# A change to a kernel

A Trainium2 kernel in raw Bass. Each change is traced through the code before it is run; then its result is given, and at the end why.

## The inputs

From the reference program:

~~~python
kernel_name = 'mk_xattn_ffn_d1_seqx_r8_48dec6'
~~~

The reference program's inputs, by name, type and shape:

~~~text
x: float32 [64, 64, 128]
ctx_1024: float32 [64, 64, 128]
L0_xattn_Wq: float32 [128, 128]
L0_xattn_bq: float32 [128]
L0_xattn_Wk: float32 [128, 128]
L0_xattn_bk: float32 [128]
L0_xattn_Wv: float32 [128, 128]
L0_xattn_bv: float32 [128]
L0_xattn_Wo: float32 [128, 128]
L0_xattn_bo: float32 [128]
L0_ffn_gate_w: float32 [8, 128]
L0_ffn_w1: float32 [8, 128, 448]
L0_ffn_w2: float32 [8, 448, 128]
L0_ffn_w3: float32 [8, 128, 448]
~~~

## The kernel

This version passes the check below. Parts that the changes do not touch are left out, as marked.

~~~python
from contextlib import ExitStack
import numpy as np
import concourse.bass as bass
from concourse import mybir
ALU = mybir.AluOpType
ACT = mybir.ActivationFunctionType
F32 = mybir.dt.float32
F32R = mybir.dt.float32r
X = mybir.AxisListType.X
SEQS, SEQ, D = 64, 64, 128
HEADS = 16
HEAD = D // HEADS
EXPERTS, TOPK, FFN = 8, 2, 448
CAP = int(SEQ * TOPK / EXPERTS * 1.25)
EPS = 1e-5
P = 128
TOKENS = SEQS * SEQ
TILES = TOKENS // P
MACROS = TILES // 4
UNITS = TILES // 2
MT = 4 * P
GROUPS = 2
GH = HEADS // GROUPS
PAIRS = GH // 2
SLOTS = EXPERTS * CAP
HALF = SLOTS // 2
ESLOTS = SEQS * CAP
PARTS = 4
PS = ESLOTS // PARTS
CHUNKS = 4
LAST = CHUNKS - 1
REST = FFN - LAST * P
assert 2 * REST == P
EARLY = dict(wk=D, wv=D, bk=1, bq=1, ident=P)
LATE = dict(wq=D, wo=D, bv=1, bo=D, gate=EXPERTS, tri=P, headmask=GH, place=CAP, rank=EXPERTS)
def constants():
    p = np.arange(P)
    return dict(
        ident=np.eye(P, dtype=np.float32),
        tri=((p[:, None] // SEQ == p[None, :] // SEQ) & (p[:, None] <= p[None, :])).astype(np.float32),
        headmask=((p[:, None] % (GH * HEAD)) // HEAD == np.arange(GH)[None, :]).astype(np.float32),
        place=np.tile(np.arange(1, CAP + 1, dtype=np.float32), (P, 1)),
        rank=np.tile(np.arange(EXPERTS, 0, -1, dtype=np.float32), (P, 1)),
    )
def used(eng, semaphore, count):
    if not isinstance(count, int) or count > 0:
        eng.wait_ge(semaphore, count)
def steps(eng, n, stages, drain=None):
    depth = max(lag for lag, _ in stages)
    head = (depth + 3) // 2
    def slot(pair, u):
        for lag, stage in stages:
            parity = (u - lag) % 2
            half = pair + (u - lag - parity) // 2
            if isinstance(pair, int) and not 0 <= 2 * half + parity < n:
                continue
            stage(half, parity)
    for pair in range(min(head, n // 2)):
        slot(pair, 0)
        slot(pair, 1)
    if head < n // 2:
        with eng.Fori(head, n // 2) as pair:
            slot(pair, 0)
            slot(pair, 1)
    for t in range(n, n + depth):
        slot(t // 2, t % 2)
        if drain:
            drain(t - n)
def build(nc, x, ctx_t, early, late, w13, w2, out):
    with ExitStack() as stack:
        sem_names = {}
        def sem(name):
            sem_names[name] = stack.enter_context(nc.semaphore(name))
            return sem_names[name]
        ARENA = 212000
        arena = -(-nc.sbuf_base // 64) * 64
        stack.enter_context(nc.sbuf_tensor("arena", [P, ARENA], mybir.dt.uint8, align_bytes=64))
        top = {}
        def place(region, name, shape, dtype=F32):
            at = top.get(region, region)
            size = 4 * int(np.prod(shape[1:]))
            top[region] = at + size
            assert at + size <= ARENA, (name, at + size - ARENA)
            at += -at % 32
            top[region] = at + size
            return nc.alloc_sbuf_tensor_at(name, shape, dtype, offset=arena + at)
        A = 0
        q_all = place(A, "q_all", [P, TOKENS])
        k_all = place(A, "k_all", [P, TOKENS])
        v_all = place(A, "v_all", [P, TILES, D])
        x_all = place(A, "x_all", [P, TILES, D])
        A2 = 1
        top[A2] = 0
# ... lines 94 to 101 left out
        top[A4] = 0
        h_all = place(A4, "h_all", [P, TILES, D])
        ht_ring = place(A4, "ht_ring", [P, 2, MT])
        logits = place(A4, "logits", [P, TILES, EXPERTS])
        rt = [place(A4, f"route_{i}", [P, TILES, EXPERTS]) for i in range(8)]
        rs = [place(A4, f"route_s{i}", [P, TILES]) for i in range(6)]
        B = 81920
        x1_all = place(B, "x1_all", [P, TILES, D])
        C = B + 16384
        comb_t = place(C, "comb_t", [P, 2, TOKENS])
# ... lines 112 to 119 left out
        DD = C + 32768
# ... lines 121 to 124 left out
        ctx_ring = place(D1, "ctx_ring", [P, 2, MT])
        xn_ring = place(D1, "xn_ring", [P, 2, 4, D])
        xnt_ring = place(D1, "xnt_ring", [P, 2, MT])
        bv_rows = place(D1, "bv_rows", [P, D])
# ... lines 129 to 134 left out
        W = DD + 32768
# ... lines 136 to 141 left out
        K = W + 33792
# ... lines 143 to 164 left out
        ident, wq_sb, wk_sb, wv_sb, wo_sb, gate_sb, bq_sb, bk_sb, bv_sb, bo_sb = (
            cv[n] for n in ("ident", "wq", "wk", "wv", "wo", "gate", "bq", "bk", "bv", "bo"))
        ps = stack.enter_context(nc.psum_tensor("ps", [P, 8, 512], F32))
# ... lines 168 to 176 left out
        s_bop = sem("bo_product")
        s_bo = sem("bo_ready")
# ... lines 179 to 183 left out
        s_xb = sem("residual_ready")
        s_xnt = sem("xnt_product")
        s_xntc = sem("xnt_ready")
        s_kp = sem("k_product")
        s_vp = sem("v_product")
        s_qp = sem("q_product")
        s_k = sem("k_ready")
        s_v = sem("v_ready")
        s_q = sem("q_ready")
# ... lines 193 to 206 left out
        s_pj = sem("out_product")
# ... lines 208 to 243 left out
        s_os = [sem(f"out_stored{u}") for u in range(2)]
        def apart(eng):
            eng.sem_inc(s_apart, 1)
        def slots_at(slots, tile):
            return slots[:, bass.ds(tile * 2 * SLOTS, 2 * SLOTS)]
        def expert_slots(slots, e, part):
            seqs = SEQS // PARTS
            return slots[:, :].rearrange("p (b s) -> p b s", b=SEQS)[
                :, part * seqs:(part + 1) * seqs, bass.ds(e * CAP, CAP)]
        UP, BOTH, DOWN = (0, LAST), 2 * LAST, 2 * LAST + 1
        LOWER, UPPER = slice(0, REST), slice(REST, P)
        block = stack.enter_context(nc.Block())
        @block.sync
        def _(sp):
            x_v = x.rearrange("(t p) d -> p t d", p=P)
            sp.dma_start(early_sb[:, :], early).then_inc(s_early, 16)
            def load_ctx(half, u):
                used(sp, s_vp, 2 * half + u - 1)
                sp.dma_start(ctx_ring[:, u, :], ctx_t[:, bass.ds((2 * half + u) * MT, MT)]).then_inc(s_ctx[u], 16)
            load_ctx(0, 0)
            sp.dma_start(x_all[:, 0:4, :], x_v[:, 0:4, :]).then_inc(s_x[0], 16)
            sp.dma_start(late_sb[:, :], late).then_inc(s_late, 16)
            load_ctx(0, 1)
            for m in range(1, MACROS):
                sp.dma_start(x_all[:, 4 * m:4 * m + 4, :], x_v[:, 4 * m:4 * m + 4, :]).then_inc(s_x[m], 16)
            with sp.Fori(1, MACROS // 2) as half:
                load_ctx(half, 0)
                load_ctx(half, 1)
            def load_weights(half, u):
                used(sp, s_wlo, 2 * (2 * half + u - 1))
                e = 2 * half + u
                sp.dma_start(w13_raw[:, u, :], w13[:, bass.ds(e * 2 * FFN, 2 * FFN)]).then_inc(s_w[u], 16)
                sp.dma_start(w2_raw[:, u, :, :], w2[:, bass.ds(e * CHUNKS, CHUNKS), :]).then_inc(s_w[u], 16)
            load_weights(0, 0)
            load_weights(0, 1)
# ... lines 279 to 282 left out
            def store(half, u):
                m = 2 * half + u
                sp.wait_ge(s_oc, m + 1)
                sp.dma_start(out_v[:, bass.ds(4 * m, 4), :], out_ring[:, u, :, :]).then_inc(s_os[u], 16)
            store(0, 0)
            store(0, 1)
            with sp.Fori(1, MACROS // 2) as half:
                store(half, 0)
                store(half, 1)
            for u in range(2):
                sp.wait_ge(s_os[u], 16 * MACROS // 2)
        @block.gpsimd
        def _(pool):
            g = nc.gpsimd
            g.memset(half_neg[:, :], -0.5).then_inc(s_hneg, 1)
            pool.wait_ge(s_hneg, 1)
            def inverse_std(n, u, taken, ve, done):
                pool.wait_ge(taken, 4 * (n + 1))
                apart(pool)
                g.tensor_scalar(var_eps[:, u, :], meanvar[:, u, :, 1], EPS, None, ALU.add).then_inc(ve, 1)
                pool.wait_ge(ve, n + 1)
                g.tensor_tensor(rstd[:, u, :], var_eps[:, u, :], half_neg[:, :], ALU.pow).then_inc(done, 1)
            def ln1(half, u):
                n = 2 * half + u
                used(pool, s_xn, 4 * (n - 1))
                inverse_std(n, u, s_mv, s_ve, s_rstd)
            def clear_diagonals():
                g.memset(q_diag[:, :, :, :], 0.0).then_inc(s_zero, 1)
                g.memset(v_diag[:, :, :, :, :, :], 0.0).then_inc(s_zero, 1)
                g.memset(onehot[:, :, :, :, :].bitcast(F32), 0.0).then_inc(s_zero, 1)
            def residual(half, u):
                m = 2 * half + u
                if isinstance(m, int) and m == 0:
                    pool.wait_ge(s_bo, 1)
                g.tensor_tensor(x1_all[:, bass.ds(4 * m, 4), :], x_all[:, bass.ds(4 * m, 4), :],
                                bo_sb.unsqueeze(1).to_broadcast([P, 4, D]), ALU.add).then_inc(s_xb, 1)
            ln1(0, 0)
            clear_diagonals()
            ln1(0, 1)
            residual(0, 0)
            residual(0, 1)
            with pool.Fori(1, MACROS // 2) as half:
                ln1(half, 0)
                ln1(half, 1)
                residual(half, 0)
                residual(half, 1)
            def spread_k(half, u):
                s = 2 * half + u
                if isinstance(s, int) and s == 0:
                    pool.wait_ge(s_k, MACROS)
                used(pool, s_sc, s - 1)
                g.tensor_tensor(k_diag[:, u, :, :, :],
                                k_all[:, bass.ds(s * P, P)].rearrange("p (b k) -> p b k", b=2).unsqueeze(2)
                                .to_broadcast([P, 2, GH, SEQ]),
                                cv["headmask"].unsqueeze(1).unsqueeze(3).to_broadcast([P, 2, GH, SEQ]),
                                ALU.mult).then_inc(s_kd, 1)
            def normalise(half, u):
                n = 2 * half + u
                pool.wait_ge(s_rd, n + 1)
                e = probs[:, u, :].rearrange("p (n k) -> p n k", k=SEQ)
                g.tensor_tensor(e, e, rden[:, u, :].unsqueeze(2).to_broadcast([P, 2 * GH, SEQ]),
                                ALU.mult).then_inc(s_pn, 1)
            def keep_meanvar(half, u):
                n = 2 * half + u
                pool.wait_ge(s_mvt, n + 1)
                apart(pool)
                g.tensor_copy(meanvar2[:, bass.ds(n, 1), :], meanvar[:, u, 0:1, :]).then_inc(s_mv2, 1)
            def ln2_rstd(m):
                tiles = slice(4 * m, 4 * m + 4)
                pool.wait_ge(s_mv2, 4 * (m + 1))
                g.tensor_scalar(rstd2[:, tiles], meanvar2[:, tiles, 1], EPS, None, ALU.add).then_inc(s_ve2, 1)
                pool.wait_ge(s_ve2, m + 1)
                g.tensor_tensor(rstd2[:, tiles], rstd2[:, tiles], half_neg[:, :], ALU.pow).then_inc(s_rstd2, 1)
            steps(pool, TILES, [(0, spread_k), (2, normalise), (8, keep_meanvar)], drain=ln2_rstd)
            def split_weights(half, u):
                e = 2 * half + u
                pool.wait_ge(s_w[u], 32 * (half + 1))
                used(pool, s_dn, PARTS * (e - 1))
                apart(pool)
                g.tensor_copy(w13_hi[:, u, :], w13_raw[:, u, :]).then_inc(s_whi, 1)
                g.tensor_copy(w2_hi[:, u, :, :], w2_raw[:, u, :, :]).then_inc(s_whi, 1)
                pool.wait_ge(s_whi, 2 * (e + 1))
                g.tensor_tensor(w13_lo[:, u, :], w13_raw[:, u, :], w13_hi[:, u, :],
                                ALU.subtract).then_inc(s_wlo, 1)
                g.tensor_tensor(w2_lo[:, u, :, :], w2_raw[:, u, :, :], w2_hi[:, u, :, :],
                                ALU.subtract).then_inc(s_wlo, 1)
            split_weights(0, 0)
            split_weights(0, 1)
            def weigh_onehot(half, u):
                n = 2 * half + u
                pool.wait_ge(s_oh, n + 1)
                used(pool, s_ctp, n - 1)
                for b in range(2):
                    rows = slice(b * SEQ, (b + 1) * SEQ)
                    g.tensor_tensor(
                        comb[rows, u, :, :].rearrange("p t (e c) -> p t e c", e=EXPERTS),
                        onehot[rows, u, :, b, :].rearrange("p t (e c) -> p t e c", e=EXPERTS).bitcast(F32),
                        prob[rows, bass.ds(2 * n, 2), :].unsqueeze(3).to_broadcast([SEQ, 2, EXPERTS, CAP]),
                        ALU.mult).then_inc(s_cb, 1)
                    pool.wait_ge(s_cb, 2 * n + b + 1)
            steps(pool, UNITS, [(0, weigh_onehot)])
            with pool.Fori(1, EXPERTS // 2) as half:
                split_weights(half, 0)
                split_weights(half, 1)
        @block.scalar
        def _(act):
            s = nc.scalar
            act.wait_ge(s_early, 16)
            def project_copies(half, u):
                m = 2 * half + u
                act.wait_ge(s_kp, m + 1)
                s.activation(k_all[:, bass.ds(m * MT, MT)], ps[:, 2, :], ACT.Identity,
                             bias=bk_sb).then_inc(s_k, 1)
                act.wait_ge(s_xnt, m + 1)
                used(act, s_qp, m - 1)
                s.copy(xnt_ring[:, u, :], ps[:, 0, :]).then_inc(s_xntc, 1)
                act.wait_ge(s_vp, m + 1)
                s.copy(v_all[:, bass.ds(4 * m, 4), :], ps[:, 3, :].rearrange("p (t d) -> p t d", t=4)
                       ).then_inc(s_v, 1)
            def q_copy(half, u):
                m = 2 * half + u
                act.wait_ge(s_qp, m + 1)
                s.activation(q_all[:, bass.ds(m * MT, MT)], ps[:, 1, :], ACT.Identity,
                             bias=bq_sb).then_inc(s_q, 1)
            steps(act, MACROS, [(0, project_copies), (1, q_copy)])
            def spread_q(half, u):
                n = 2 * half + u
                if isinstance(n, int) and n == 0:
                    act.wait_ge(s_zero, 2)
                    act.wait_ge(s_q, MACROS)
                    act.wait_ge(s_v, MACROS)
                used(act, s_sc, n - 1)
                for g in range(GROUPS):
                    rows = slice(g * SEQ, (g + 1) * SEQ)
                    ins = s.copy(q_diag[rows, u, :, g * SEQ:(g + 1) * SEQ],
                                 q_all[rows, bass.ds(n * P, P)].rearrange("p (b q) -> p b q", b=2))
                ins.then_inc(s_qd, 1)
            def spread_v(half, u):
                n = 2 * half + u
                used(act, s_av, n - 1)
                for b in range(2):
                    src = v_all[b * SEQ:(b + 1) * SEQ, bass.ds(n, 1), :].rearrange(
                        "p o (g c h d) -> p (o g) c h d", g=2 * GROUPS, c=2, h=2)
                    for h in range(2):
                        to = v_diag[h * SEQ:(h + 1) * SEQ, u, b, :, :, :].rearrange("p g c n -> p (g c n)")
                        to = to.rearrange("p (g x) -> p g x", x=64)
                        first = HEAD * h
                        for c in range(2):
                            ins = s.copy(to[:, :, 48 * c + first:48 * c + first + HEAD], src[:, :, c, h, :])
                ins.then_inc(s_vd, 1)
            def exponential(half, u):
                n = 2 * half + u
                act.wait_ge(s_sub, n + 1)
                s.activation(probs[:, u, :], probs[:, u, :], ACT.Exp, scale=HEAD ** -0.5).then_inc(s_exp, 1)
            def probs_copy(half, u):
                n = 2 * half + u
                act.wait_ge(s_pt, n + 1)
                used(act, s_av, n - 1)
                s.copy(probs_t[:, u, :].rearrange("p (b n) -> p b n", b=2), ps[:, 4:6, :]).then_inc(s_ptc, 1)
            def o_copy(half, u):
                n = 2 * half + u
                act.wait_ge(s_av, n + 1)
                used(act, s_pj, n - 1)
                s.copy(ot_ring[:, u, :], ps[:, 6 + u, 0:P]).then_inc(s_otc, 1)
            def h_turn_copy(half, u):
                m = 2 * half + u
                act.wait_ge(s_htp, m + 1)
                used(act, s_lgp, m - 1)
                s.copy(ht_ring[:, u, :], ps[:, u, :]).then_inc(s_ht, 1)
            def h_high(half, u):
                m = 2 * half + u
                act.wait_ge(s_h, 4 * (m + 1))
                s.copy(h_hi[:, bass.ds(4 * m, 4), :], h_all[:, bass.ds(4 * m, 4), :]).then_inc(s_hhi, 1)
            def logits_copy(half, u):
                m = 2 * half + u
                act.wait_ge(s_lgp, m + 1)
                s.copy(logits[:, bass.ds(4 * m, 4), :],
                       ps[:, 2 + u, 0:4 * EXPERTS].rearrange("p (t e) -> p t e", t=4)).then_inc(s_lg, 1)
            def ln2_slot(i):
                if i == 0:
                    act.wait_ge(s_kd, TILES)
                for lag, stage in ((4, logits_copy), (2, h_turn_copy), (1, h_high)):
                    if 0 <= i - lag < MACROS:
                        stage((i - lag) // 2, (i - lag) % 2)
            steps(act, TILES, [(4, probs_copy), (2, exponential), (5, o_copy), (0, spread_q), (3, spread_v)],
                  drain=ln2_slot)
            for i in range(5, MACROS + 4):
                ln2_slot(i)
            act.wait_ge(s_rt, 2)
            s.activation(rt[1][:, :, :], rt[0][:, :, :], ACT.Exp).then_inc(s_rexp, 1)
            def slots_copy(half, u):
                n = 2 * half + u
                for t in range(2):
                    act.wait_ge(s_g[t], n + 1)
                    s.copy(slots_at(slots_hi, 2 * n + t), ps[:, 4 * u + t, 0:2 * SLOTS]).then_inc(s_gc[t], 1)
            def comb_copy(half, u):
                n = 2 * half + u
                act.wait_ge(s_ctp, n + 1)
                s.copy(comb_t[0:HALF, :, bass.ds(n * 2 * P, 2 * P)].rearrange("p h (t n) -> p h t n", t=2),
                       ps[0:HALF, 4 * u:4 * u + 4, 3 * P:4 * P].rearrange("p (h t) n -> p h t n", h=2)
                       ).then_inc(s_ctc, 1)
            steps(act, UNITS, [(0, slots_copy), (1, comb_copy)])
            def high_part(tile, part, c):
                rows = UPPER if c == LAST else slice(0, P)
                act.wait_ge(s_gt, tile * CHUNKS + c + 1)
                if c == 0:
                    used(act, s_dn, tile - 1)
                s.copy(gated_hi[rows, part % 2, c, :], gated[rows, c % 2, :]).then_inc(s_ghi, 1)
            def expert(half, u):
                for part in range(PARTS):
                    tile = (2 * half + u) * PARTS + part
                    for c in range(CHUNKS):
# ... lines 495 to 497 left out
                        if c == LAST:
                            s.activation(silu[UPPER, c % 2, :], ps[LOWER, BOTH, 0:PS], ACT.Silu).then_inc(s_si, 1)
                        else:
                            s.activation(silu[:, c % 2, :], ps[:, UP[0] + c, 0:PS], ACT.Silu).then_inc(s_si, 1)
                        if c > 0:
                            high_part(tile, part, c - 1)
                        elif not isinstance(tile, int) or tile > 0:
                            high_part(tile - 1, (part - 1) % PARTS, LAST)
            expert(0, 0)
# ... lines 507 to 511 left out
            def slot_copy(half, u):
                m = 2 * half + u
                for bank in range(0, 4, 2):
                    act.wait_ge(s_st[bank], m + 1)
                    used(act, s_cm, m - 1)
                    s.copy(slot_rows[0:HALF, u, 4 * bank:4 * bank + 4, :],
                           ps[0:HALF, bank, :].rearrange("p (n d) -> p n d", n=4)).then_inc(s_sr[bank], 1)
            steps(act, MACROS, [(0, slot_copy)])
        @block.vector
        def _(dve):
            v = nc.vector
            def norm_stats(src, n, u, bn, mv):
                for t in range(4):
                    v.bn_stats(stats[:, u, t, :], src[:, bass.ds(4 * n + t, 1), :].rearrange("p t d -> p (t d)")
                               ).then_inc(bn, 1)
                dve.wait_ge(bn, 4 * (n + 1))
                apart(dve)
                for t in range(4):
                    v.bn_aggr(meanvar[:, u, t, :], stats[:, u, t, :]).then_inc(mv, 1)
            def ln1_stats(m):
                u = m % 2
                dve.wait_ge(s_x[m], 16)
                norm_stats(x_all, m, u, s_bn, s_mv)
            def ln1_apply(half, u):
                m = 2 * half + u
                dve.wait_ge(s_rstd, m + 1)
                used(dve, s_xnt, m - 1)
                for t in range(4):
                    v.tensor_scalar(xn_ring[:, u, t, :].unsqueeze(1), x_all[:, bass.ds(4 * m + t, 1), :],
                                    meanvar[:, u, t, 0:1], rstd[:, u, t:t + 1],
                                    ALU.subtract, ALU.mult).then_inc(s_xn, 1)
            for m in range(MACROS + 1):
                if m < MACROS:
                    used(dve, s_xn, 4 * (m - 1))
                    ln1_stats(m)
                if m == 0:
                    dve.wait_ge(s_late, 16)
                    v.tensor_scalar(bv_rows[:, :], cv["tri"], 0.0, bv_sb, ALU.mult, ALU.add).then_inc(s_bvr, 1)
                if m == 1:
                    dve.wait_ge(s_bop, 1)
                    v.tensor_tensor(bo_sb, ps[:, 7, 0:D], bo_sb, ALU.add).then_inc(s_bo, 1)
                if m >= 1:
                    ln1_apply((m - 1) // 2, (m - 1) % 2)
            NB = 2 * GH
            def head_scores(u):
                return ps[:, 2 * u:2 * u + 2, :].rearrange("p b (h k) -> p (b h) k", k=SEQ)
            def maximum(half, u):
                n = 2 * half + u
                dve.wait_ge(s_sc, n + 1)
                v.tensor_reduce(row_max[:, u, :], head_scores(u), X, ALU.max).then_inc(s_mx, 1)
            def shift(half, u):
                n = 2 * half + u
                dve.wait_ge(s_mx, n + 1)
                used(dve, s_pt, n - 1)
                v.tensor_tensor(probs[:, u, :].rearrange("p (n k) -> p n k", k=SEQ), head_scores(u),
                                row_max[:, u, :].unsqueeze(2).to_broadcast([P, NB, SEQ]),
                                ALU.subtract).then_inc(s_sub, 1)
            def denominator(half, u):
                n = 2 * half + u
                dve.wait_ge(s_exp, n + 1)
                v.tensor_reduce(row_sum[:, u, :], probs[:, u, :].rearrange("p (n k) -> p n k", k=SEQ), X,
                                ALU.add).then_inc(s_sum, 1)
                dve.wait_ge(s_sum, n + 1)
                used(dve, s_pn, n - 1)
                v.reciprocal(rden[:, u, :], row_sum[:, u, :]).then_inc(s_rd, 1)
            def add_residual(half, u):
                n = 2 * half + u
                if isinstance(n, int) and n == 0:
                    dve.wait_ge(s_xb, MACROS)
                dve.wait_ge(s_pj, n + 1)
                v.tensor_tensor(x1_all[:, bass.ds(n, 1), :], ps[:, 6 + u, P:P + D].unsqueeze(1),
                                x1_all[:, bass.ds(n, 1), :], ALU.add).then_inc(s_x1, 1)
            def ln2_stats(half, u):
                n = 2 * half + u
                dve.wait_ge(s_x1, n + 1)
                used(dve, s_mvt, n - 1)
                apart(dve)
                v.bn_stats(stats[:, u, 0, :], x1_all[:, bass.ds(n, 1), :].rearrange("p t d -> p (t d)")
                           ).then_inc(s_bn2, 1)
            def ln2_meanvar(half, u):
                n = 2 * half + u
                dve.wait_ge(s_bn2, n + 1)
                used(dve, s_mv2, n - 1)
                apart(dve)
                v.bn_aggr(meanvar[:, u, 0, :], stats[:, u, 0, :]).then_inc(s_mvt, 1)
            def ln2_apply(half, u):
                m = 2 * half + u
                if m == 0:
                    dve.wait_ge(s_qd, TILES)
                dve.wait_ge(s_rstd2, m + 1)
                for t in range(4):
                    tile = bass.ds(4 * m + t, 1)
                    v.tensor_scalar(h_all[:, tile, :], x1_all[:, tile, :],
                                    meanvar2[:, tile, 0], rstd2[:, tile],
                                    ALU.subtract, ALU.mult).then_inc(s_h, 1)
            def h_low(half, u):
                m = 2 * half + u
                dve.wait_ge(s_hhi, m + 1)
                v.tensor_tensor(h_lo[:, bass.ds(4 * m, 4), :], h_all[:, bass.ds(4 * m, 4), :],
                                h_hi[:, bass.ds(4 * m, 4), :].bitcast(F32), ALU.subtract).then_inc(s_hlo, 1)
            def ln2_slot(m):
                if m < MACROS:
                    ln2_apply(m // 2, m % 2)
                if m >= 2:
                    h_low((m - 2) // 2, m % 2)
# ... lines 617 to 620 left out
            done = [0]
            def then(ins):
                done[0] += 1
                ins.then_inc(s_rt, 1)
                dve.wait_ge(s_rt, done[0])
            def wide(a):
                return a[:, :].unsqueeze(2).to_broadcast([P, TILES, EXPERTS])
            rank = cv["rank"].unsqueeze(1).to_broadcast([P, TILES, EXPERTS])
            dve.wait_ge(s_lg, MACROS)
            then(v.tensor_reduce(rs[0][:, :], logits[:, :, :], X, ALU.max))
            then(v.tensor_tensor(rt[0][:, :, :], logits[:, :, :], wide(rs[0]), ALU.subtract))
# ... lines 632 to 635 left out
            def first_largest(values, largest, equal, weighted, best, chosen):
                then(v.tensor_reduce(largest[:, :], values[:, :, :], X, ALU.max))
                then(v.tensor_tensor(equal[:, :, :], values[:, :, :], wide(largest), ALU.is_equal))
                then(v.tensor_tensor(weighted[:, :, :], equal[:, :, :], rank, ALU.mult))
                then(v.tensor_reduce(best[:, :], weighted[:, :, :], X, ALU.max))
                then(v.tensor_tensor(chosen[:, :, :], weighted[:, :, :], wide(best), ALU.is_equal))
# ... lines 642 to 649 left out
            def one_hot(half, u):
# ... lines 651 to 656 left out
                for b in range(2):
                    rows = slice(b * SEQ, (b + 1) * SEQ)
                    ins = v.tensor_tensor(
# ... lines 660 to 662 left out
                        ALU.is_equal)
                ins.then_inc(s_oh, 1)
            def slots_copy(half, u):
                n = 2 * half + u
                for t in range(2):
                    dve.wait_ge(s_g[2 + t], n + 1)
                    v.tensor_copy(slots_at(slots_lo, 2 * n + t), ps[:, 4 * u + 2 + t, 0:2 * SLOTS]
                                  ).then_inc(s_gc[2 + t], 1)
            steps(dve, UNITS, [(0, one_hot), (1, slots_copy)])
            def expert_out_copy(tile, e, part):
                dve.wait_ge(s_dn, tile + 1)
                v.tensor_copy(expert_slots(expert_out, e, part),
                              ps[:, DOWN, 0:PS].rearrange("p (b c) -> p b c", c=CAP)).then_inc(s_eo, 1)
            def low_part(tile, part, c):
                dve.wait_ge(s_ghi, tile * CHUNKS + c + 1)
                if c == 0:
                    used(dve, s_dn, tile - 1)
                rows, low = (UPPER, gated_hi[LOWER, part % 2, c, :]) if c == LAST else \
                    (slice(0, P), gated_lo[:, part % 2, c, :])
                v.tensor_tensor(low, gated[rows, c % 2, :], gated_hi[rows, part % 2, c, :].bitcast(F32),
                                ALU.subtract).then_inc(s_glo, 1)
            def expert(half, u):
                e = 2 * half + u
                for part in range(PARTS):
                    tile = e * PARTS + part
                    for c in range(CHUNKS):
# ... lines 689 to 693 left out
                        used(dve, s_glo, q - 1)
                        rows, bank = (UPPER, BOTH) if c == LAST else (slice(0, P), UP[1] + c)
                        v.tensor_tensor(gated[rows, c % 2, :], ps[rows, bank, 0:PS], silu[rows, c % 2, :],
                                        ALU.mult).then_inc(s_gt, 1)
                        if c > 0:
                            low_part(tile, part, c - 1)
                        elif not isinstance(tile, int) or tile > 0:
                            low_part(tile - 1, (part - 1) % PARTS, LAST)
                    if not isinstance(tile, int) or tile > 0:
                        expert_out_copy(tile - 1, e if part else e - 1, (part - 1) % PARTS)
            for i in range(4):
                dve.wait_ge(s_g[i], UNITS)
# ... lines 706 to 712 left out
            def slot_copy(half, u):
                m = 2 * half + u
                for bank in range(1, 4, 2):
                    dve.wait_ge(s_st[bank], m + 1)
                    used(dve, s_cm, m - 1)
                    v.tensor_copy(slot_rows[0:HALF, u, 4 * bank:4 * bank + 4, :],
                                  ps[0:HALF, bank, :].rearrange("p (n d) -> p n d", n=4)).then_inc(s_sr[bank], 1)
            def add_experts(half, u):
                m = 2 * half + u
                dve.wait_ge(s_cm, m + 1)
                used(dve, s_os[u], 16 * half)
                v.tensor_tensor(out_ring[:, u, :, :], ps[:, 4 + u, :].rearrange("p (t d) -> p t d", t=4),
                                x1_all[:, bass.ds(4 * m, 4), :], ALU.add).then_inc(s_oc, 1)
            steps(dve, MACROS, [(0, slot_copy), (1, add_experts)])
        @block.tensor
        def _(pe):
            mm = nc.tensor.matmul
            turn = nc.tensor.transpose
            pe.wait_ge(s_early, 16)
            def project(half, u):
                m = 2 * half + u
                pe.wait_ge(s_ctx[u], 16 * (half + 1))
                used(pe, s_k, m)
                mm(ps[:, 2, :], wk_sb, ctx_ring[:, u, :], start=True, stop=True).then_inc(s_kp, 1)
                used(pe, s_v, m)
                for t in range(4):
                    ins = mm(ps[:, 3, t * D:(t + 1) * D], ctx_ring[:, u, t * P:(t + 1) * P], wv_sb,
                             start=True, stop=True)
                ins.then_inc(s_vp, 1)
                if isinstance(m, int) and m == 0:
                    pe.wait_ge(s_bvr, 1)
                    mm(ps[:, 7, 0:D], bv_rows[:, :], wo_sb, start=True, stop=True).then_inc(s_bop, 1)
                pe.wait_ge(s_xn, 4 * (m + 1))
                used(pe, s_xntc, m)
                for t in range(4):
                    ins = turn(ps[:, 0, t * P:(t + 1) * P], xn_ring[:, u, t, :], ident)
                ins.then_inc(s_xnt, 1)
            def project_q(half, u):
                m = 2 * half + u
                pe.wait_ge(s_xntc, m + 1)
                used(pe, s_q, m)
                mm(ps[:, 1, :], wq_sb, xnt_ring[:, u, :], start=True, stop=True).then_inc(s_qp, 1)
            steps(pe, MACROS, [(0, project), (1, project_q)])
            def scores(half, u):
                n = 2 * half + u
                if isinstance(n, int) and n == 0:
                    pe.wait_ge(s_q, MACROS)
                    pe.wait_ge(s_v, MACROS)
                pe.wait_ge(s_qd, n + 1)
                pe.wait_ge(s_kd, n + 1)
                used(pe, s_sub, n - 1)
                for b in range(2):
                    ins = mm(ps[:, 2 * u + b, :], q_diag[:, u, b, :], k_diag[:, u, b, :, :], start=True, stop=True)
                ins.then_inc(s_sc, 1)
            def turn_probs(half, u):
                n = 2 * half + u
                pe.wait_ge(s_pn, n + 1)
                used(pe, s_ptc, n)
                for i in range(2 * PAIRS):
                    ins = turn(ps[:, 4 + i // 4, (i % 4) * P:(i % 4 + 1) * P], probs[:, u, i * P:(i + 1) * P], ident)
                ins.then_inc(s_pt, 1)
            def weigh(half, u):
                n = 2 * half + u
                pe.wait_ge(s_vd, n + 1)
                pe.wait_ge(s_ptc, n + 1)
                used(pe, s_x1, n - 1)
                for b in range(2):
                    for g in range(GROUPS):
                        for c in range(PAIRS):
                            rows = 32 * (2 * g + c // 2)
                            src = (b * PAIRS + c) * P + g * SEQ
                            ins = mm(ps[rows:rows + 32, 6 + u, b * SEQ:(b + 1) * SEQ], v_diag[:, u, b, g, c, :],
                                     probs_t[:, u, src:src + SEQ], start=(c % 2 == 0), stop=(c % 2 == 1))
                ins.then_inc(s_av, 1)
            def out_product(half, u):
                n = 2 * half + u
                pe.wait_ge(s_otc, n + 1)
                mm(ps[:, 6 + u, P:P + D], ot_ring[:, u, :], wo_sb, start=True, stop=True).then_inc(s_pj, 1)
            def h_turn(m):
                if m == 0:
                    pe.wait_ge(s_sub, TILES)
                pe.wait_ge(s_h, 4 * (m + 1))
                used(pe, s_ht, m - 1)
                for t in range(4):
                    ins = turn(ps[:, m % 2, t * P:(t + 1) * P], h_all[:, 4 * m + t, :], ident)
                ins.then_inc(s_htp, 1)
            def route(m):
                pe.wait_ge(s_ht, m + 1)
                used(pe, s_lg, m - 1)
                for t in range(4):
                    ins = mm(ps[:, 2 + m % 2, t * EXPERTS:(t + 1) * EXPERTS], ht_ring[:, m % 2, t * P:(t + 1) * P],
                             gate_sb, start=True, stop=True)
                ins.then_inc(s_lgp, 1)
            def ln2_slot(m):
                if m < MACROS:
                    h_turn(m)
                if m >= 2:
                    route(m - 2)
            steps(pe, TILES, [(0, scores), (2, turn_probs), (3, weigh), (4, out_product)], drain=ln2_slot)
            for m in range(4, MACROS + 2):
                ln2_slot(m)
            pe.wait_ge(s_rt, 17)
            mm(ps[:, 5, 0:TILES * EXPERTS], cv["tri"], rt[7][:, :, :], start=True, stop=True).then_inc(s_pos, 1)
            def gather(n, lo):
                u = n % 2
                if lo == 0:
                    pe.wait_ge(s_oh, n + 1)
                if n == 0:
                    pe.wait_ge(s_hlo if lo else s_hhi, MACROS)
                part = h_lo if lo else h_hi
                for t in range(2):
                    used(pe, s_gc[2 * lo + t], n - 1)
                if lo == 0:
                    used(pe, s_ctc, n - 1)
                for t in range(2):
                    mm(ps[:, 4 * u + 2 * lo + t, 0:2 * SLOTS], part[:, 2 * n + t, :], onehot[:, u, t, :, :],
                       start=True, stop=True).then_inc(s_g[2 * lo + t], 1)
            def turn_comb(n):
                u = n % 2
                pe.wait_ge(s_cb, 2 * (n + 1))
                for i in range(4):
                    pe.wait_ge(s_gc[i], n + 1)
                for h in range(2):
                    for t in range(2):
                        ins = turn(ps[0:HALF, 4 * u + 2 * h + t, 3 * P:4 * P],
                                   comb[:, u, t, h * HALF:(h + 1) * HALF], ident)
                ins.then_inc(s_ctp, 1)
            for n in range(UNITS + 1):
                if n < UNITS:
# ... lines 842 to 846 left out
            def up(tile, e, part, u):
                hi, lo = expert_slots(slots_hi, e, part), expert_slots(slots_lo, e, part)
                def products(bank, first, done):
                    to, cols = ps[:, bank, 0:PS], slice(first, first + P)
                    mm(to, w13_lo[:, u, cols], hi, start=True, stop=False)
                    mm(to, w13_hi[:, u, cols], lo, start=False, stop=False)
                    mm(to, w13_hi[:, u, cols], hi, start=False, stop=True).then_inc(done, 1)
                for c in range(LAST):
                    used(pe, s_si, (tile - 1) * CHUNKS + c + 1)
# ... lines 856 to 860 left out
            def down(tile, part, u):
                used(pe, s_eo, tile)
                bank, u2 = ps[:, DOWN, 0:PS], part % 2
                for c in range(LAST):
                    pe.wait_ge(s_ghi, tile * CHUNKS + c + 1)
                    mm(bank, w2_lo[:, u, c, :], gated_hi[:, u2, c, :], start=(c == 0), stop=False)
                    mm(bank, w2_hi[:, u, c, :], gated_hi[:, u2, c, :], start=False, stop=False)
                    pe.wait_ge(s_glo, tile * CHUNKS + c + 1)
# ... lines 869 to 871 left out
                pe.wait_ge(s_glo, (tile + 1) * CHUNKS)
                mm(bank, w2_hi[:, u, LAST, :], gated_hi[:, u2, LAST, :], start=False, stop=True).then_inc(s_dn, 1)
            def expert(half, u):
                e = 2 * half + u
                pe.wait_ge(s_wlo, 2 * (e + 1))
                for part in range(PARTS):
                    tile = e * PARTS + part
                    up(tile, e, part, u)
                    if not isinstance(tile, int) or tile > 0:
                        down(tile - 1, (part - 1) % PARTS, u if part else 1 - u)
# ... lines 882 to 890 left out
            def turn_slots(m):
                for bank in range(4):
                    used(pe, s_sr[bank], m)
                    for i in range(4):
                        ins = turn(ps[0:HALF, bank, i * D:(i + 1) * D],
                                   expert_out[:, (16 * m + 4 * bank + i) * HALF:(16 * m + 4 * bank + i + 1) * HALF], ident)
                    ins.then_inc(s_st[bank], 1)
            def combine(m):
                used(pe, s_oc, m - 1)
                for b in range(8):
                    if b % 2 == 0:
                        pe.wait_ge(s_sr[b // 2], m + 1)
                    rows = slice(b % 2 * SEQ, (b % 2 + 1) * SEQ)
                    for h in range(2):
                        ins = mm(ps[rows, 4 + m % 2, b // 2 * D:(b // 2 + 1) * D],
                                 comb_t[0:HALF, h, m * MT + b * SEQ:m * MT + (b + 1) * SEQ],
                                 slot_rows[0:HALF, m % 2, 2 * b + h, :], start=(h == 0), stop=(h == 1))
                ins.then_inc(s_cm, 1)
            pe.wait_ge(s_eo, EXPERTS * PARTS)
            for m in range(MACROS + 1):
# ... lines 911 to 914 left out
def kernel(**inputs):
# ... lines 916 to 919 left out
    def laid(name):
        return _np.asarray(inputs[name])
# ... lines 922 to 927 left out
    def packed(columns):
        return _np.ascontiguousarray(_np.concatenate([small[n] for n in columns], axis=1))
# ... lines 930 to 941 left out
    args = [nc.dram_tensor(f"in_{n}", a.shape, _mybir.dt.from_np(a.dtype), kind="ExternalInput").ap()
            for n, a in arrays.items()]
    out = nc.dram_tensor("out", (TOKENS, D), _mybir.dt.float32, kind="ExternalOutput").ap()
# ... lines 945 to 948 left out
~~~

## The check

Each version is built for the chip and then run in the instruction-level simulator with its race detector on. The run must end, and the outputs must be finite and agree with the reference within bounds. A version can fail by a data race, a semaphore race, a deadlock, NaN or inf, wrong values, a read of memory that it has not written, or a refusal by the build. The simulator fills memory that was never written with NaN and refuses most reads of bytes that still belong to an earlier tile.

## Change 1, to the kernel above

~~~diff
--- before.py
+++ after.py
@@ -19,6 +19,7 @@
 MACROS = TILES // 4
 UNITS = TILES // 2
 MT = 4 * P
+LED = MACROS - 2
 GROUPS = 2
 GH = HEADS // GROUPS
 PAIRS = GH // 2
@@ -45,7 +46,7 @@
 def used(eng, semaphore, count):
     if not isinstance(count, int) or count > 0:
         eng.wait_ge(semaphore, count)
-def steps(eng, n, stages, drain=None):
+def steps(eng, n, stages, lead=None, drain=None):
     depth = max(lag for lag, _ in stages)
     head = (depth + 3) // 2
     def slot(pair, u):
@@ -56,8 +57,10 @@
                 continue
             stage(half, parity)
     for pair in range(min(head, n // 2)):
-        slot(pair, 0)
-        slot(pair, 1)
+        for u in range(2):
+            if lead:
+                lead(2 * pair + u)
+            slot(pair, u)
     if head < n // 2:
         with eng.Fori(head, n // 2) as pair:
             slot(pair, 0)
@@ -312,24 +315,21 @@
                 g.memset(onehot[:, :, :, :, :].bitcast(F32), 0.0).then_inc(s_zero, 1)
             def residual(half, u):
                 m = 2 * half + u
-                if isinstance(m, int) and m == 0:
-                    pool.wait_ge(s_bo, 1)
                 g.tensor_tensor(x1_all[:, bass.ds(4 * m, 4), :], x_all[:, bass.ds(4 * m, 4), :],
                                 bo_sb.unsqueeze(1).to_broadcast([P, 4, D]), ALU.add).then_inc(s_xb, 1)
             ln1(0, 0)
             clear_diagonals()
             ln1(0, 1)
-            residual(0, 0)
-            residual(0, 1)
+            pool.wait_ge(s_bo, 1)
             with pool.Fori(1, MACROS // 2) as half:
+                residual(half - 1, 0)
+                residual(half - 1, 1)
                 ln1(half, 0)
                 ln1(half, 1)
-                residual(half, 0)
-                residual(half, 1)
             def spread_k(half, u):
                 s = 2 * half + u
-                if isinstance(s, int) and s == 0:
-                    pool.wait_ge(s_k, MACROS)
+                if isinstance(s, int) and s % 4 == 0:
+                    pool.wait_ge(s_k, 1 if s == 0 else MACROS)
                 used(pool, s_sc, s - 1)
                 g.tensor_tensor(k_diag[:, u, :, :, :],
                                 k_all[:, bass.ds(s * P, P)].rearrange("p (b k) -> p b k", b=2).unsqueeze(2)
@@ -353,7 +353,10 @@
                 g.tensor_scalar(rstd2[:, tiles], meanvar2[:, tiles, 1], EPS, None, ALU.add).then_inc(s_ve2, 1)
                 pool.wait_ge(s_ve2, m + 1)
                 g.tensor_tensor(rstd2[:, tiles], rstd2[:, tiles], half_neg[:, :], ALU.pow).then_inc(s_rstd2, 1)
-            steps(pool, TILES, [(0, spread_k), (2, normalise), (8, keep_meanvar)], drain=ln2_rstd)
+            def last_residuals(t):
+                if 2 <= t < 4:
+                    residual(MACROS // 2 - 1, t - 2)
+            steps(pool, TILES, [(0, spread_k), (2, normalise), (8, keep_meanvar)], lead=last_residuals, drain=ln2_rstd)
             def split_weights(half, u):
                 e = 2 * half + u
                 pool.wait_ge(s_w[u], 32 * (half + 1))
@@ -391,26 +394,32 @@
             def project_copies(half, u):
                 m = 2 * half + u
                 act.wait_ge(s_kp, m + 1)
-                s.activation(k_all[:, bass.ds(m * MT, MT)], ps[:, 2, :], ACT.Identity,
+                s.activation(k_all[:, bass.ds(m * MT, MT)], ps[:, 6, :], ACT.Identity,
                              bias=bk_sb).then_inc(s_k, 1)
                 act.wait_ge(s_xnt, m + 1)
                 used(act, s_qp, m - 1)
-                s.copy(xnt_ring[:, u, :], ps[:, 0, :]).then_inc(s_xntc, 1)
+                s.copy(xnt_ring[:, u, :], ps[:, 4, :]).then_inc(s_xntc, 1)
                 act.wait_ge(s_vp, m + 1)
-                s.copy(v_all[:, bass.ds(4 * m, 4), :], ps[:, 3, :].rearrange("p (t d) -> p t d", t=4)
+                s.copy(v_all[:, bass.ds(4 * m, 4), :], ps[:, 7, :].rearrange("p (t d) -> p t d", t=4)
                        ).then_inc(s_v, 1)
             def q_copy(half, u):
                 m = 2 * half + u
                 act.wait_ge(s_qp, m + 1)
-                s.activation(q_all[:, bass.ds(m * MT, MT)], ps[:, 1, :], ACT.Identity,
+                s.activation(q_all[:, bass.ds(m * MT, MT)], ps[:, 5, :], ACT.Identity,
                              bias=bq_sb).then_inc(s_q, 1)
-            steps(act, MACROS, [(0, project_copies), (1, q_copy)])
+            def project_slot(t):
+                if t < MACROS:
+                    project_copies(t // 2, t % 2)
+                if 1 <= t <= MACROS:
+                    q_copy((t - 1) // 2, (t - 1) % 2)
+            for t in range(LED):
+                project_slot(t)
             def spread_q(half, u):
                 n = 2 * half + u
                 if isinstance(n, int) and n == 0:
                     act.wait_ge(s_zero, 2)
-                    act.wait_ge(s_q, MACROS)
-                    act.wait_ge(s_v, MACROS)
+                if isinstance(n, int) and n % 4 == 0:
+                    act.wait_ge(s_q, 1 if n == 0 else MACROS)
                 used(act, s_sc, n - 1)
                 for g in range(GROUPS):
                     rows = slice(g * SEQ, (g + 1) * SEQ)
@@ -419,6 +428,8 @@
                 ins.then_inc(s_qd, 1)
             def spread_v(half, u):
                 n = 2 * half + u
+                if isinstance(n, int) and n % 4 == 0:
+                    act.wait_ge(s_v, 1 if n == 0 else MACROS)
                 used(act, s_av, n - 1)
                 for b in range(2):
                     src = v_all[b * SEQ:(b + 1) * SEQ, bass.ds(n, 1), :].rearrange(
@@ -465,7 +476,7 @@
                     if 0 <= i - lag < MACROS:
                         stage((i - lag) // 2, (i - lag) % 2)
             steps(act, TILES, [(4, probs_copy), (2, exponential), (5, o_copy), (0, spread_q), (3, spread_v)],
-                  drain=ln2_slot)
+                  lead=lambda t: project_slot(LED + t - 1) if t else None, drain=ln2_slot)
             for i in range(5, MACROS + 4):
                 ln2_slot(i)
             act.wait_ge(s_rt, 2)
@@ -549,7 +560,7 @@
                     v.tensor_scalar(bv_rows[:, :], cv["tri"], 0.0, bv_sb, ALU.mult, ALU.add).then_inc(s_bvr, 1)
                 if m == 1:
                     dve.wait_ge(s_bop, 1)
-                    v.tensor_tensor(bo_sb, ps[:, 7, 0:D], bo_sb, ALU.add).then_inc(s_bo, 1)
+                    v.tensor_tensor(bo_sb, ps[:, 0, 0:D], bo_sb, ALU.add).then_inc(s_bo, 1)
                 if m >= 1:
                     ln1_apply((m - 1) // 2, (m - 1) % 2)
             NB = 2 * GH
@@ -733,31 +744,36 @@
                 m = 2 * half + u
                 pe.wait_ge(s_ctx[u], 16 * (half + 1))
                 used(pe, s_k, m)
-                mm(ps[:, 2, :], wk_sb, ctx_ring[:, u, :], start=True, stop=True).then_inc(s_kp, 1)
+                mm(ps[:, 6, :], wk_sb, ctx_ring[:, u, :], start=True, stop=True).then_inc(s_kp, 1)
                 used(pe, s_v, m)
                 for t in range(4):
-                    ins = mm(ps[:, 3, t * D:(t + 1) * D], ctx_ring[:, u, t * P:(t + 1) * P], wv_sb,
+                    ins = mm(ps[:, 7, t * D:(t + 1) * D], ctx_ring[:, u, t * P:(t + 1) * P], wv_sb,
                              start=True, stop=True)
                 ins.then_inc(s_vp, 1)
                 if isinstance(m, int) and m == 0:
                     pe.wait_ge(s_bvr, 1)
-                    mm(ps[:, 7, 0:D], bv_rows[:, :], wo_sb, start=True, stop=True).then_inc(s_bop, 1)
+                    mm(ps[:, 0, 0:D], bv_rows[:, :], wo_sb, start=True, stop=True).then_inc(s_bop, 1)
                 pe.wait_ge(s_xn, 4 * (m + 1))
                 used(pe, s_xntc, m)
                 for t in range(4):
-                    ins = turn(ps[:, 0, t * P:(t + 1) * P], xn_ring[:, u, t, :], ident)
+                    ins = turn(ps[:, 4, t * P:(t + 1) * P], xn_ring[:, u, t, :], ident)
                 ins.then_inc(s_xnt, 1)
             def project_q(half, u):
                 m = 2 * half + u
                 pe.wait_ge(s_xntc, m + 1)
                 used(pe, s_q, m)
-                mm(ps[:, 1, :], wq_sb, xnt_ring[:, u, :], start=True, stop=True).then_inc(s_qp, 1)
-            steps(pe, MACROS, [(0, project), (1, project_q)])
+                mm(ps[:, 5, :], wq_sb, xnt_ring[:, u, :], start=True, stop=True).then_inc(s_qp, 1)
+            def project_slot(t):
+                if t < MACROS:
+                    project(t // 2, t % 2)
+                if 1 <= t <= MACROS:
+                    project_q((t - 1) // 2, (t - 1) % 2)
+            for t in range(LED):
+                project_slot(t)
             def scores(half, u):
                 n = 2 * half + u
                 if isinstance(n, int) and n == 0:
-                    pe.wait_ge(s_q, MACROS)
-                    pe.wait_ge(s_v, MACROS)
+                    pe.wait_ge(s_bo, 1)
                 pe.wait_ge(s_qd, n + 1)
                 pe.wait_ge(s_kd, n + 1)
                 used(pe, s_sub, n - 1)
@@ -766,6 +782,9 @@
                 ins.then_inc(s_sc, 1)
             def turn_probs(half, u):
                 n = 2 * half + u
+                if isinstance(n, int) and n == 0:
+                    pe.wait_ge(s_xntc, MACROS)
+                    pe.wait_ge(s_q, MACROS)
                 pe.wait_ge(s_pn, n + 1)
                 used(pe, s_ptc, n)
                 for i in range(2 * PAIRS):
@@ -773,6 +792,9 @@
                 ins.then_inc(s_pt, 1)
             def weigh(half, u):
                 n = 2 * half + u
+                if isinstance(n, int) and n == 0:
+                    pe.wait_ge(s_k, MACROS)
+                    pe.wait_ge(s_v, MACROS)
                 pe.wait_ge(s_vd, n + 1)
                 pe.wait_ge(s_ptc, n + 1)
                 used(pe, s_x1, n - 1)
@@ -808,7 +830,8 @@
                     h_turn(m)
                 if m >= 2:
                     route(m - 2)
-            steps(pe, TILES, [(0, scores), (2, turn_probs), (3, weigh), (4, out_product)], drain=ln2_slot)
+            steps(pe, TILES, [(0, scores), (2, turn_probs), (3, weigh), (4, out_product)],
+                  lead=lambda t: project_slot(LED + t), drain=ln2_slot)
             for m in range(4, MACROS + 2):
                 ln2_slot(m)
             pe.wait_ge(s_rt, 17)
~~~

### Trace

1. The hunks in diff order.
- `LED = MACROS - 2` is 6, from MACROS = 8 and TILES = 32.
- `steps` gains `lead`, called before each slot of the unrolled head.
- Pool: residuals run one macro later, 6 and 7 through `last_residuals`; the `s_bo` wait moves ahead of the loop; `spread_k` waits `s_k` for 1, then 8. Touches x1_all, s_xb, k_all, k_diag.
- Act: projection reads banks 6, 4, 7, 5 instead of 2, 0, 3, 1; slots 0..5 are unrolled and the rest ride in `lead`; `s_q` and `s_v` waits are split.
- DVE: the bo product is read from bank 0, not 7.
- PE: projection writes banks 6, 7, 4, 5 and the bo product bank 0; `scores` waits `s_bo`; `turn_probs(0)` waits `s_xntc`, `s_q`; `weigh(0)` waits `s_k`, `s_v`; `lead` runs `project_slot(6 + t)`.

2. Coverage of the leads. PE depth is 4, head (4+3)//2 = 3, so t = 0..5. Slots 6..11 are called: slot 6 gives project(6), project_q(5); slot 7 gives project(7), project_q(6); slot 8 gives project_q(7); 9..11 do nothing. Act depth is 5, head 4, t = 0..7: slot 6 at t=1, 7 at t=2, 8 at t=3. Pool depth is 8, head 5, t = 0..9: residual(3,0) at t=2 and residual(3,1) at t=3, which are m = 6 and 7. The Pool loop has half = 1, 2, 3: residuals 0..5 and ln1 2..7. Every macro is done once, and s_xb reaches 8.

3. Are the residuals' operands ready? Residual m follows ln1(m) on Pool, whose `pool.wait_ge(taken, 4 * (n + 1))` follows DVE's `dve.wait_ge(s_x[m], 16)`. bo_sb is covered by `pool.wait_ge(s_bo, 1)` before the loop. The reader has `dve.wait_ge(s_xb, MACROS)` before add_residual(0), so the late 6 and 7 are ordered too. `half - 1` is the same kind of index arithmetic as `2 * half + u - 1` in load_ctx.

4. Can the `s_bo` wait hang Pool? DVE at m=0 does stats and s_bvr; at m=1 it does stats(1), with no wait on s_xn, then waits s_bop. PE project(0) raises s_bop after s_bvr, before any s_xn wait. Nothing there needs Pool, so s_bo arrives.

5. Pool's spread_k reads headmask from the late DMA and k_all. The late bytes are ordered through s_late, then DVE, then s_bo. k_all tiles 0..3 are columns 0..511, macro 0, covered by s_k ≥ 1. s=4 lies in the unrolled head (s = 0..9), so its `s % 4 == 0` wait for 8 is issued; all later tiles follow it.

6. Act reads its own earlier writes. spread_q(0) waits s_q ≥ 1, enough for tiles 0..3. n=4 is at t=4, a Python integer in the head, and waits 8; q_copy(7) was issued at t=3. spread_v has lag 3: n=0 at t=3 waits s_v ≥ 1, and n=4 at t=7, the last head slot, waits 8. The Fori starts with spread_v at n=5, after that wait. If the lag had pushed n=4 into the Fori, the isinstance test would have dropped it; 7 < 8 closes this.

7. PSUM banks. Bank 0: the bo product is written, DVE reads it and raises s_bo, and scores(0) has `pe.wait_ge(s_bo, 1)`. scores(1) takes banks 2 and 3, which projection no longer uses. Banks 4 and 5: Act reads of xnt(7) and q(7) must end before turn_probs(0); `pe.wait_ge(s_xntc, MACROS)` and `pe.wait_ge(s_q, MACROS)` say so. Banks 6 and 7: k(7) and v(7) are read by Act; weigh(0) waits s_k 8 and s_v 8, and weigh(1), out_product and both parities come later on PE. In the overlap DVE is on banks 0..3 and Act on 4..7, so no two engines share a bank. The Trainium skill's PSUM page makes concurrent access by bank and quadrant an error, and also says matmul start flags clear bits over the bank. The v products are single start/stop groups, so nothing is pending there.

8. Does the interleaving deadlock?
- PE t=0: project(6) needs s_k, s_v, s_xntc ≥ 6 (Act slot 5) and s_xn 28. DVE apply(6) needs s_rstd 7 and s_xnt 5. project_q(5) needs s_q 5, from slot 5. scores(0) needs s_qd 1 (Act t=0, waiting only s_zero 2 and s_q 1) and s_kd 1 (Pool after its loop).
- PE t=1: project(7) needs s_k 7, from Act t=1's lead, which needs PE slot 6, already issued. s_xn 32 needs apply(7), hence s_xnt 6, from project(5). project_q(6) needs s_xntc 7 from the same Act lead.
- PE t=2: project_q(7) needs s_xntc 8 and s_q 7 from Act slot 7 at t=2, ahead of exponential(0). scores(2) needs s_qd 3: Act spread_q(2) waits s_sc ≥ 1, met by scores(0). exponential(0) needs s_sub 1, DVE after scores(0). s_kd 3 needs s_sc ≥ 1.
- turn_probs(0) needs s_q 8: Act t=3 lead, q_copy(7), whose s_qp 8 was raised in PE's t=2 lead. Act reaches t=3 after spread_q(2).
- PE t=3: weigh(0) needs s_vd 1 from Act t=3, where spread_q(3) needs s_sc 2; and s_ptc 1 from Act t=4. turn_probs(1) also waits s_ptc 1, and probs_copy(0) needs only s_pt 1.
No cycle appears.

9. DVE and Pool at that point. DVE finishes apply(7) before its attention stages, needing s_rstd 8 and s_xnt 6; Pool's ln1(7) needs s_xn 24. Pool at t=2 does residual(6), spread_k(2), normalise(0) on s_rd 1. add_residual wants s_xb 8, reached in Pool's t=3 lead; that lead needs nothing beyond Pool t=2.

10. Do attention buffers share bytes with the D1 rings, live longer now? q_diag, v_diag and onehot were cleared during projection before. k_diag used to be written after s_k 8 while xn and xnt work of macro 7 was still open. For probs, probs_t and ot_ring the old order came through s_q and s_v at 8 in scores. Their placement is left out (lines 112 to 119). Their sizes can be summed: 2048 + 8192 + 4096 + 8192 + 8192 + 1024 = 31744 for q_diag, k_diag, v_diag, probs, probs_t and ot_ring, which suits the 32768 bytes of comb_t; this is plausible, not shown.

11. meanvar and stats are rewritten by ln2 only after DVE's own ln1, and Pool's read of meanvar precedes s_rstd 8. Each changed wait has one incrementing engine: s_k, s_q, s_v and s_xntc from Act, s_bo from DVE. The printed callers pass `drain=` by name, so the new `lead` position is harmless.

12. Weighing: no ordering fault is found in printed lines. The riskiest new access is turn_probs(0) writing banks 4 and 5 while macro 7's copies may be open; `pe.wait_ge(s_xntc, MACROS)` with `pe.wait_ge(s_q, MACROS)` closes it. The residue is the unprinted placement of probs, which could give a race if it overlapped the D1 rings. The forecast is a pass.

Verdict before the run: it passes the check (chance of passing: 86 in 100).

### Result

The version passed the check.

## Why change 1 passed

A near version failed with a data race:

~~~text
RaceCondition: Single-core race (core 0)
READ(late_sb_100) without proper synchronization with prior op WRITE(late_sb_100) which is DVE instruction #18, but this READ is only synchronized with DVE instructions through #17.
Prior Instruction I-1749 : DVE TensorTensor wait:S[bo_product]>=1 out=[dt.float32@late_sb_100_set+257:[[557, 128], [1, 128]]] in=[dt.float32@ps_set:[[4096, 128], [1, 128]], dt.float32@late_sb_100_set+257:[[557, 128], [1, 128]]] op=AluOpType.add  update:S[bo_ready]++1
[cut]
~~~

From that version to this one:

~~~diff
--- before.py
+++ after.py
@@ -316,6 +316,4 @@
             def residual(half, u):
                 m = 2 * half + u
-                if isinstance(half, int):
-                    pool.wait_ge(s_bo, 1)
                 g.tensor_tensor(x1_all[:, bass.ds(4 * m, 4), :], x_all[:, bass.ds(4 * m, 4), :],
                                 bo_sb.unsqueeze(1).to_broadcast([P, 4, D]), ALU.add).then_inc(s_xb, 1)
@@ -323,4 +321,5 @@
             clear_diagonals()
             ln1(0, 1)
+            pool.wait_ge(s_bo, 1)
             with pool.Fori(1, MACROS // 2) as half:
                 residual(half - 1, 0)
~~~

The easiest place to break is the bias read in Pool's residuals. DVE's `v.tensor_tensor(bo_sb, ps[:, 0, 0:D], bo_sb, ALU.add).then_inc(s_bo, 1)` rewrites `bo_sb` in place, and Pool reads it in every `residual`. The change takes the wait out of `residual` and issues `pool.wait_ge(s_bo, 1)` once, before `pool.Fori`, so all eight residuals follow it.

The near version guarded the wait with `if isinstance(half, int):`. Calls in the loop pass `half - 1` built from the loop register, so residuals 0 to 5 got no wait; only the last two, called with an integer, did. Its message says a read of `late_sb_100` was ordered only through DVE instruction #17, while #18, the add with `update:S[bo_ready]++1`, wrote it. The reader is cut off; likely it is the loop's first residual. The rule, an explicit wait across engines before a dependent read, comes from the message and the code.

The moved banks hold through `pe.wait_ge(s_bo, 1)` in `scores`, `s_xntc` and `s_q` at 8 in `turn_probs`, and `s_k` and `s_v` at 8 in `weigh`. The early starts hold because each wait for 8 at n = 4 lies in an unrolled head: `spread_v`, with lag 3, meets it at t = 7, the last head slot. Variants without these lines: not run.

On a chip. No chip run of this version is shown, and a pass in the simulator leaves that open.

The trace in hindsight. The forecast was right. Step 3 decided it: it names `pool.wait_ge(s_bo, 1)` as what covers `bo_sb`, the line the near version lacked; step 4 shows that this wait cannot hang. The weighing named the bank 4 and 5 writes as riskiest, which is a sound but different place.

Step 7 says "so no two engines share a bank". That is false: PE writes bank 0 and DVE reads it, and PE shares 4 to 7 with Act; semaphores keep those accesses apart. Step 1 says that the residuals "run one macro later". That is false: `half` counts pairs of macros, so `residual(half - 1, u)` is one loop trip, that is two macros, behind the `ln1(half, u)` of its trip, but residuals 0 to 5 are still issued in the same order as before, and only 6 and 7 move later. The other counts, recounted, hold, 31744 bytes included.

Step 10 rested on placements left out. The pass settles for the simulator that no race arises there; the addresses stay unprinted.

To carry over. When calls move into a register-indexed loop, check that a wait inside the callee guarded by `isinstance(..., int)` is still issued before the first loop trip reads the data.
